# A change to a kernel

A Trainium2 kernel in raw Bass. Each change is traced through the code before it is run; then its result is given, and at the end why.

## The inputs

From the reference program:

~~~python
kernel_name = 'mk_cond_resid_d4_seqx_r4_20ee24'
~~~

The reference program's inputs, by name, type and shape:

~~~text
x: float32 [4, 512, 512]
cond_2048: float32 [4, 512]
L0_cond_W_emb: float32 [512, 1024]
L0_cond_b_emb: float32 [1024]
L0_cond_g_norm: float32 [512]
L0_cond_W_qkv: float32 [512, 1536]
L0_cond_g_q: float32 [32]
L0_cond_g_k: float32 [32]
L0_cond_W_out: float32 [512, 512]
L1_cond_W_ih: float32 [512, 1536]
L1_cond_W_hh: float32 [512, 1536]
L1_cond_b_ih: float32 [1536]
L1_cond_b_hh: float32 [1536]
L3_cond_b: float32 [512]
~~~

## The kernel

This version passes the check below. Parts that the changes do not touch are left out, as marked.

~~~python
import concourse.bass as bass
from concourse import mybir
from contextlib import ExitStack
F32 = mybir.dt.float32
ALU = mybir.AluOpType
ACT = mybir.ActivationFunctionType
AX = mybir.AxisListType
B, T, D, HEADS = 4, 512, 512, 16
P = 128
C = D // P
NG = 4
DH = D // HEADS
TAPS = B
PAD = TAPS - 1
TP = T + PAD
TB = T // P
NI = C * B
EPS = 1e-6
R_COND, R_GN, R_B3, R_BES, R_BEH, R_BI, R_BH, R_GQ, R_GK = 0, 4, 5, 6, 7, 8, 11, 14, 15
class Queue:
    def __init__(self, sem):
        self.sem, self.items, self.at, self.dmas = sem, [], {}, []
    def add(self, name, waits, fn, dmas=1):
        assert name not in self.at, name
        self.items.append((name, waits, fn))
        self.at[name] = len(self.items)
        self.dmas.append(dmas)
    def run(self, eng, passes, apart=None):
        if isinstance(self.sem, list):
            for sem, n in zip(self.sem, self.dmas):
                eng.sem_inc(sem, 16 * n)
        else:
            eng.sem_inc(self.sem, len(self.items))
        if passes == 1:
            self.one_pass(eng, 0, apart, alone=True)
        else:
            with eng.Fori(0, passes) as it:
                self.one_pass(eng, it, apart)
    def one_pass(self, eng, it, apart, alone=False):
        passed = {}
        for i, (name, waits, fn) in enumerate(self.items):
            for w in waits:
                q, other, before = w if len(w) == 3 else (*w, False)
# ... lines 44 to 48 left out
                else:
# ... lines 50 to 54 left out
                    sem, value = q.sem, it * total + (total + n)
                eng.wait_ge(sem, value)
                if apart is not None:
                    eng.sem_inc(apart, 1)
            done = fn(eng, it)
            if isinstance(self.sem, list):
                for d in done:
                    d.then_inc(self.sem[i], 16)
                assert len(done) == self.dmas[i]
            else:
                done.then_inc(self.sem, 1)
def regroup(src, dst):
    return (src.rearrange("p (g c j) -> p c g j", g=NG, c=C), dst.rearrange("p (c g j) -> p c g j", g=NG, c=C))
def load_rows(eng, dst, src):
    rows = src.rearrange("(g c j) n -> g j c n", g=NG, c=C)
    return [eng.dma_start(dst[32 * g:32 * g + 32], rows[g]) for g in range(NG)]
def build(nc, x, cond, W_emb, b_emb, g_norm, W_qkv, g_q, g_k, W_out, W_ih, W_hh, b_ih, b_hh, b3, out):
    with ExitStack() as ctx:
        def sb(name, shape):
            return ctx.enter_context(nc.sbuf_tensor(name, shape, F32))
        def sem(name):
            return ctx.enter_context(nc.semaphore(name))
        bank = [ctx.enter_context(nc.psum_tensor(f"bank{i}", [P, 512], F32)) for i in range(8)]
        whh = sb("whh", [P, C, 3 * D])
        seq = sb("seq", [P, NI, TP])
        ident = sb("ident", [P, P])
        vecT = sb("vecT", [P, C, 32])
        bias_g = sb("bias_g", [P, 3, C])
        tap = sb("tap", [P, TAPS, NI, 2])
        b3x = sb("b3x", [P, NI, 2])
        arena = sb("arena", [P, 48 * (T + 1)])
        arena2 = sb("arena2", [P, NI * TP])
        gi = arena[:].rearrange("p (t i) -> p t i", i=48)
        seq2 = arena2[:].rearrange("p (i t) -> p i t", i=NI)
        wih = arena2[:, 0:C * 3 * D].rearrange("p (c n) -> p c n", c=C)
        at = [0]
        def take(n):
            at[0] += n
            assert at[0] <= 48 * T
            return arena[:, at[0] - n:at[0]]
        wqkv = take(C * 3 * D).rearrange("p (c n) -> p c n", c=C)
# ... lines 96 to 109 left out
        NP = 8
# ... lines 111 to 120 left out
        seq5 = seq[:].rearrange("p (h b c) t -> p h b c t", h=2, b=B)
        def seq_at(c, b):
            return seq5[:, c // 2, bass.ds(b, 1), c % 2, PAD:TP]
        NS, QK, SS, OB = 3, 5, 6, 7
        OBANK = [1, 4, 6, 5]
        LAG = 3
        NM = HEADS * TB
        MC = NG * TB
        wq = wqkv.rearrange("p k (s c n) -> p k s c n", s=3, c=C)
        wo = wout.rearrange("p k (c n) -> p k c n", c=C)
        def phase(name, batches, attend, prepare):
# ... lines 132 to 134 left out
            first = batches[0]
            def following(b):
                return b + (first + 1)
            def own(b):
                return b + first
            def load_x():
                qs_.add("x", [(qa, "xp3", True), (qa, "sq3", True)],
                        lambda e, b: [e.dma_start(x_nat, xv[bass.ds(following(b), 1)].rearrange("a p t n -> p (a t) n"))])
            def scale_now():
                qv.add("cur", [(qv, f"mod{C - 1}")], lambda e, b: e.tensor_copy(
                    cur, modT[:].rearrange("p s c b -> p (s c) b")[:, :, bass.ds(following(b), 1)]
                    .rearrange("p (s c) b -> p s (c b)", s=2)))
# ... lines 147 to 152 left out
            def group(t):
                def copy(e, b):
                    src, dst = regroup(x_nat[:, t, :], xp[:, t, :])
                    return e.activation(dst, src, ACT.Copy)
                qa.add(f"xp{t}", [(qs_, "x"), (qg, "o23", True)], copy)
            def transposes(e, dst, c):
                for t in range(TB):
                    last = e.transpose(dst[:, 128 * t:128 * t + 128], xp[:, t, 128 * c:128 * c + 128], ident[:])
                return last
# ... lines 162 to 167 left out
            def scale_x(t):
                qv.add(f"xn{t}", [(qa, "rsx"), (qp, "tx3")],
                       lambda e, b: e.tensor_scalar(xp[:, t, :], xp[:, t, :], rsx[:, t:t + 1], None, ALU.mult))
# ... lines 171 to 185 left out
            def tiles_done(c):
                return (qp, f"S{MC * (c - 2) + MC - 1}") if c >= 2 else (
                    (qp, f"S{NM - 1}", True) if c else (qp, f"S{3 * MC - 1}"))
            def pbank(s):
                return QK if attend or s == 0 else OB
# ... lines 191 to 221 left out
            def mask(c, g):
                qg.add(f"qm{c}{g}", [(qv, f"qn{c}"), (qv, f"maskn{NG - 1}"), tiles_done(c)],
                       lambda e, b: e.tensor_scalar(qm[:, c % 2, g, :], qn, maskn[:, g:g + 1], 1.0,
                                                    ALU.mult, ALU.mult))
            def before(q, name, m, n):
                return (q, f"{name}{m - n}") if m >= n else (q, f"{name}{NM + m - n}", True)
            def slot(m):
                return slice(m % NP, m % NP + 1)
            def products(m):
                c, g, t = m // MC, m // TB % NG, m % TB
                free = (qa, f"e{m - NS}") if m >= NS else (qv, "o10", True) if m == 1 else (qa, f"e{NM - 1}", True)
                qp.add(f"S{m}", [(qg, f"qm{c}3", c == 0), (qv, f"kn{c}", c == 0), free],
                       lambda e, b: e.matmul(bank[m % NS][:], qm[:, c % 2, g, 128 * t:128 * t + 128], kT[:, c % 2, :],
                                             start=True, stop=True))
                qv.add(f"mn{m}", [(qp, f"S{m}"), before(qa, "e", m, NP)],
                       lambda e, b: e.tensor_reduce(mn[:, slot(m)], bank[m % NS][:], AX.X, ALU.min))
# ... lines 238 to 263 left out
            def values(c):
# ... lines 265 to 273 left out
                qa.add(f"oe{c}", [(qp, f"pv{c}"), (qv, "o13", True)],
                       lambda e, b: e.activation(oT[:, c, :], bank[OB][:], ACT.Copy))
            def oproj(c, chunks):
                def products(e, b):
                    for k in chunks:
                        last = e.matmul(bank[OBANK[c]][:], wo[:, k, c], oT[:, k, :], start=k == 0, stop=k == C - 1)
                    return last
                return products
            def project_o_early(c):
                prior = ((qa, f"e{NM - 1}"), (qv, f"p{NM - 1}"))[c]
                qp.add(f"op{c}early", [(qa, "oe2"), prior], oproj(c, range(C - 1)))
            def project_o(c):
                prior = [[], [], [(qa, "kl0"), (qa, "kl3")], [(qv, "kn0"), (qv, "kn3")]][c]
                qp.add(f"op{c}", [(qa, "oe3")] + prior, oproj(c, range(C - 1 if c < 2 else 0, C)))
                tmp = xp[:, c, :]
                qv.add(f"o1{c}", [(qp, f"op{c}"), (qg, f"o2{c}", True)],
                       lambda e, b: e.tensor_tensor(tmp, bank[OBANK[c]][:], oT[:, c, :], ALU.add))
                qg.add(f"o2{c}", [(qv, f"o1{c}"), (qa, f"xr{c}", True)],
                       lambda e, b: e.tensor_tensor(seq_at(c, own(b)), seq_at(c, own(b)),
                                                    tmp.rearrange("p (a t) -> p a t", a=1), ALU.add))
# ... lines 294 to 310 left out
            def load_weights():
                qs_.add("wqkv", [], lambda e, b: load_rows(e, whh[:], W_qkv), NG)
                qs_.add("wout", [], lambda e, b: load_rows(e, v_nat, W_out), NG)
# ... lines 314 to 328 left out
            def modulation():
# ... lines 330 to 344 left out
                for c in range(C):
                    qv.add(f"mod{c}", [(qv, f"scale{c}")], lambda e, b, c=c: e.tensor_scalar(
                        modT[:, 0, c, :], modT[:, 0, c, :], vecT[:, c, R_GN:R_GN + 1], None, ALU.mult))
            def regroup_all(name, src, dst, queues, waits, order):
                for i in order:
                    a, d = regroup(src[:, i * D:i * D + D], dst[:, i * D:i * D + D])
                    if queues[i % len(queues)] is qa:
                        qa.add(f"{name}{i}", waits, lambda e, b, a=a, d=d: e.activation(d, a, ACT.Copy))
                    else:
                        qv.add(f"{name}{i}", waits, lambda e, b, a=a, d=d: e.tensor_copy(d, a))
            def flat(v):
                return v.rearrange("p c n -> p (c n)")
            def spread_vectors():
                for q in range(2):
                    qv.add(f"bias{q}", [(qv, "vecT")], lambda e, b, q=q: e.tensor_tensor(
                        bias_g[:, q, :], vecT[:, :, R_BI + q], vecT[:, :, R_BH + q], ALU.add))
# ... lines 361 to 441 left out
            if attend and not prepare:
                qs_.add("wih", [(qp, "k3")], lambda e, b: load_rows(e, wqkv, W_ih), NG)
                regroup_all("ih", flat(wqkv), flat(wih), (qa, qv), [(qs_, "wih"), (qp, "pv3")], range(3 * C))
            if attend:
# ... lines 446 to 448 left out
            with nc.Block() as block:
                @block.sync
                def _(e):
                    if attend and prepare:
                        for d in load_rows(e, whh[:], W_hh):
                            d.then_inc(s_whh, 16)
                    qs_.run(e, passes)
                    if not prepare:
                        e.wait_ge(s_whh, NG * 16)
                @block.scalar
                def _(e):
                    e.preload_act_table_set("natural_log_exp_and_others")
                    qw.run(e, passes)
                    qa.run(e, passes)
                @block.vector
                def _(e):
                    qv.run(e, passes)
                @block.gpsimd
                def _(e):
                    qg.run(e, passes, apart=s_apart)
                @block.tensor
                def _(e):
                    qp.run(e, passes)
# ... lines 472 to 474 left out
        phase("most", list(range(B - 1)), attend=True, prepare=True)
        phase("last", [B - 1], attend=True, prepare=False)
        ga, gv, gp = Queue(sem("gi_act")), Queue(sem("gi_dve")), Queue(sem("gi_pe"))
        wi = wih.rearrange("p k (q c n) -> p k q c n", q=3, c=C)
        gi6 = arena[:, 0:48 * T].rearrange("p (t q h b c) -> p t q h b c", q=3, h=2, b=B, c=2)
        for i in range(3 * C):
            q, c = i // C, i % C
            def prod(e, b, i=i, q=q, c=c):
                for k in range(C):
                    last = e.matmul(bank[i % 6][:], wi[:, k, q, c], seq_at(k, b), start=k == 0, stop=k == C - 1)
                return last
            qe = (ga, gv)[i % 2]
            gp.add(f"g{i}", [(qe, f"g{i - 6}") if i >= 6 else (qe, f"g{i + 6}", True)], prod)
            dst = gi6[:, :, q, c // 2, :, c % 2]
            if i % 2 == 0:
                ga.add(f"g{i}", [(gp, f"g{i}")], lambda e, b, i=i, q=q, c=c, dst=dst: e.activation(
                    dst[:, :, bass.ds(b, 1)], bank[i % 6][:].rearrange("p (t a) -> p t a", a=1), ACT.Identity,
                    bias=bias_g[:, q, c:c + 1]))
            else:
                gv.add(f"g{i}", [(gp, f"g{i}")], lambda e, b, i=i, q=q, c=c, dst=dst: e.tensor_scalar(
                    dst[:, :, bass.ds(b, 1)], bank[i % 6][:].rearrange("p (t a) -> p t a", a=1),
                    bias_g[:, q, c:c + 1], None, ALU.add))
        with nc.Block() as block:
            @block.tensor
            def _(e):
                gp.run(e, B)
            @block.scalar
            def _(e):
                ga.run(e, B)
            @block.vector
            def _(e):
                gv.run(e, B)
        used = [0]
        prob_flat = prob[:].rearrange("p a t -> p (a t)")
        def tile(shape):
            n = 1
            for d in shape[1:]:
                n *= d
            used[0] += n
            assert used[0] <= NP * T
            v = prob_flat[:, used[0] - n:used[0]]
            return v if len(shape) == 2 else v.rearrange("p (a b) -> p a b", a=shape[1])
        hb = tile([P, 2, 4 * NI])
        tr_rz = tile([P, 2, P])
        s_rz_ = tile([P, 2 * NI])
        gin = tile([P, 2, 2 * NI])
        r_d0 = tile([P, 3 * NI])
        n_d1 = tile([P, 2, 3 * 64])
        scA = tile([P, 3 * NI])
        m_d0 = tile([P, 4 * NI])
        z_d1 = tile([P, 4 * NI])
        prd = tile([P, 2, TAPS * NI * 2])
        st = {n: sem(n) for n in ("s_clear", "s_h", "s_rz", "s_n", "s_tr", "s_sum", "s_sig", "s_pre", "s_gi",
                                  "s_tanh", "s_x3", "s_pool")}
        RZ, BN = ((0, 0), (1, 2)), (3, 4)
        N_CLEAR = 23
        def every(ap, n):
            return ap.rearrange("p (i s) -> p i s", s=n)
        def of_half(tile_, h, w):
            return tile_[:, w * h:w * h + w]
        OB0, NOB, NNAT = 5, 3, 6
        POOL_OPS = 9
# ... lines 537 to 541 left out
        def out_turn(e):
            for i, (t, b) in enumerate(units):
                if b == 0:
                    e.wait_ge(st["s_pool"], POOL_OPS * (P // 2) * (t + 1))
                if i >= NOB:
                    e.wait_ge(s_nat[(i - NOB) % 2], (i - NOB) // 2 + 1)
                for c in range(C):
                    last = e.transpose(
                        bank[OB0 + i % NOB][:].rearrange("p (g c j) -> p g c j", g=NG, c=C)[:, :, c, :],
                        seq5[:, c // 2, b, c % 2, P * t:P * t + P], ident[:])
                last.then_inc(s_turned, 1)
        def out_copy(e, odd, copy):
            for i in range(odd, len(units), 2):
                if i >= NNAT:
                    e.wait_ge(s_store[i % NNAT], 16 * (i // NNAT))
                e.wait_ge(s_turned, i + 1)
                copy(nat[:, i % NNAT, :], bank[OB0 + i % NOB][:]).then_inc(s_nat[odd], 1)
        def out_store(e):
            for i, (t, b) in enumerate(units):
                e.wait_ge(s_nat[i % 2], i // 2 + 1)
                e.dma_start(out[b, P * t:P * t + P, :], nat[:, i % NNAT, :]).then_inc(s_store[i % NNAT], 16)
            for i in range(NNAT):
                e.wait_ge(s_store[i], 16 * len(range(i, len(units), NNAT)))
        with nc.Block() as block:
            @block.sync
            def _(e):
                out_store(e)
            @block.vector
            def _(e):
                c = st["s_clear"]
                for v in (r_d0[:], m_d0[:], n_d1[:], bank[0][:, 0:P], bank[1][:, 0:P], bank[2][:, 0:P],
                          bank[3][:, 0:64], bank[4][:, 0:64], seq2[:, :, 0:PAD], gi[:, T, :]):
                    e.memset(v, 0.0).then_inc(c, 1)
                e.memset(z_d1[:], -1.0).then_inc(c, 1)
                e.wait_ge(c, 11)
                e.memset(every(z_d1[:], 4)[:, :, 0], 0.0).then_inc(c, 1)
                e.memset(every(r_d0[:], 3)[:, :, 1], 1.0).then_inc(c, 1)
                for h in range(2):
                    for b in range(B):
                        e.tensor_copy(n_d1[:, h, 6 * b:6 * b + 6].rearrange("p (i s) -> p i s", s=3)[:, :, 1],
                                      vecT[:, 2 * h:2 * h + 2, R_BH + 2]).then_inc(c, 1)
                for h in range(2):
                    src = vecT[:, 2 * h:2 * h + 2, 0:B].rearrange("p c b -> p b c")
                    dst = [of_half(v, h, 2 * NI).rearrange("p (b c s) -> p b c s", b=B, c=2)
                           for v in (hb[:, 0, :], m_d0)]
                    e.tensor_copy(dst[0][:, :, :, 3], src)
                    e.tensor_copy(dst[1][:, :, :, 2], src).then_inc(c, 1)
                e.wait_ge(c, N_CLEAR)
                with e.Fori(0, T // 2) as it:
                    for u in range(2):
                        t = it * 2 + u
                        t1 = e.snap(t + 1)
                        half = (e.snap(2 * t + 1), e.snap(2 * t + 2))
                        turned = [e.snap(4 * t + i) for i in (1, 2, 3, 4)]
                        h4 = e.snap(2 * t + 4)
                        now = e.snap(t + PAD)
                        def turn_rz(h):
                            e.wait_ge(st["s_rz"], half[h])
                            e.transpose(tr_rz[:, h, :].rearrange("p (q i c) -> p q c i", c=2, q=2),
                                        bank[RZ[h][u]][:, 0:P].rearrange("p (q c i) -> p q c i", q=2, c=2)
                                        ).then_inc(st["s_tr"], 1)
                        def add_input(h):
                            e.wait_ge(st["s_tr"], turned[(0, 2)[h]])
                            e.tensor_tensor(of_half(s_rz_, h, NI).rearrange("p (q i) -> p q i", q=2),
                                            tr_rz[:, h, :].rearrange("p (q i) -> p q i", q=2)[:, :, 0:8],
                                            gin[:, u, :].rearrange("p (q h i) -> p h q i", q=2, h=2)[:, h],
                                            ALU.add).then_inc(st["s_sum"], 1)
                        def turn_n(h):
                            e.wait_ge(st["s_n"], half[h])
                            e.transpose(n_d1[:, h, :].rearrange("p (i c s) -> p c i s", c=2, s=3)[:, :, :, 0],
                                        bank[BN[h]][:, 0:64].rearrange("p (c i) -> p c i", c=2)
                                        ).then_inc(st["s_tr"], 1)
                        def scan_a(h):
                            e.wait_ge(st["s_tr"], turned[(1, 3)[h]])
                            e.wait_ge(st["s_sig"], half[h])
                            e.tensor_tensor_scan(of_half(scA, h, 24), of_half(r_d0, h, 24), n_d1[:, h, 0:24], 0.0,
                                                 ALU.mult, ALU.add).then_inc(st["s_pre"], 1)
                        def scan_b(h):
                            e.wait_ge(st["s_tanh"], half[h])
                            e.tensor_tensor_scan(of_half(hb[:, 1 - u, :], h, 2 * NI), of_half(m_d0, h, 2 * NI),
                                                 of_half(z_d1, h, 2 * NI), 0.0, ALU.subtract, ALU.mult
                                                 ).then_inc(st["s_h"], 1)
                        turn_rz(0)
                        e.wait_ge(st["s_gi"], t1)
                        add_input(0)
                        turn_n(0)
                        scan_a(0)
                        turn_rz(1)
                        scan_b(0)
                        add_input(1)
                        turn_n(1)
                        scan_a(1)
                        scan_b(1)
                        e.wait_ge(st["s_h"], h4)
                        e.tensor_tensor(seq[:, :, bass.ds(now, 1)], seq[:, :, bass.ds(now, 1)],
                                        every(hb[:, 1 - u, :], 4)[:, :, 3:4], ALU.add).then_inc(st["s_x3"], 1)
                out_copy(e, 1, lambda d, s: e.tensor_copy(d, s))
            @block.scalar
            def _(e):
                e.wait_ge(st["s_clear"], N_CLEAR)
                e.preload_act_table_set("sigmoid_and_others")
                n_in = n_d1[:, :, 0:24].rearrange("p h (i s) -> p h i s", s=3)[:, :, :, 2]
                e.sem_inc(st["s_h"], 2)
                def bring(t, u):
                    e.activation(gin[:, u:u + 1, :], gi[:, bass.ds(t, 1), 0:2 * NI], ACT.Copy)
                    e.activation(n_in, gi[:, bass.ds(t, 1), 2 * NI:3 * NI].rearrange("p a (h i) -> p (a h) i", h=2),
                                 ACT.Copy).then_inc(st["s_gi"], 1)
                bring(0, 0)
                with e.Fori(0, T // 2) as it:
                    for u in range(2):
                        t = it * 2 + u
                        half = (e.snap(2 * t + 1), e.snap(2 * t + 2))
                        h4, following = e.snap(2 * t + 4), e.snap(t + 1)
                        for h in range(2):
                            e.wait_ge(st["s_sum"], half[h])
                            e.activation(every(of_half(r_d0, h, 24), 3)[:, :, 2], of_half(s_rz_, h, NI)[:, 0:8],
                                         ACT.Sigmoid).then_inc(st["s_sig"], 1)
                            e.activation(every(of_half(z_d1, h, 2 * NI), 4)[:, :, 2], of_half(s_rz_, h, NI)[:, 8:16],
                                         ACT.Sigmoid)
                            e.wait_ge(st["s_pre"], half[h])
                            pre = every(of_half(scA, h, 24), 3)[:, :, 2:3]
                            dst = of_half(m_d0, h, 2 * NI).rearrange("p (i a s) -> p i a s", a=2, s=2)
                            e.activation(dst[:, :, :, 1], pre.broadcast_to([P, 8, 2]), ACT.Tanh, scale=-1.0
                                         ).then_inc(st["s_tanh"], 1)
                        bring(following, 1 - u)
                        e.wait_ge(st["s_h"], h4)
                        e.activation(every(m_d0[:], 4)[:, :, 2], every(hb[:, 1 - u, :], 4)[:, :, 3], ACT.Copy)
                out_copy(e, 0, lambda d, s: e.activation(d, s, ACT.Copy))
            @block.tensor
            def _(e):
                e.wait_ge(st["s_clear"], N_CLEAR)
                wv = whh[:].rearrange("p c (q G n) -> p c q G n", q=3, G=NG)
                with e.Fori(0, T // 2) as it:
                    for u in range(2):
                        t = it * 2 + u
                        half = (e.snap(2 * t + 1), e.snap(2 * t + 2))
                        hv = hb[:, u, :].rearrange("p (h b c s) -> p h b c s", h=2, c=2, s=4)
                        def products(dst, gates, h, chunks):
                            n = (gates.stop - gates.start) * 64
                            for k in chunks:
                                for G in range(NG):
                                    last = e.matmul(bank[dst][32 * G:32 * G + B, 0:n], hv[:, k // 2, :, k % 2, 3],
                                                    wv[:, k, gates, G, 64 * h:64 * h + 64],
                                                    start=k == 0, stop=k == C - 1)
                            return last
                        rz, n = slice(0, 2), slice(2, 3)
                        e.wait_ge(st["s_h"], half[0])
                        products(RZ[0][u], rz, 0, (0, 1))
                        products(BN[0], n, 0, (0, 1))
                        products(RZ[1][u], rz, 1, (0,))
                        e.wait_ge(st["s_h"], half[1])
                        products(RZ[0][u], rz, 0, (2, 3)).then_inc(st["s_rz"], 1)
                        products(BN[0], n, 0, (2, 3)).then_inc(st["s_n"], 1)
                        products(RZ[1][u], rz, 1, (1, 2, 3)).then_inc(st["s_rz"], 1)
                        products(BN[1], n, 1, range(C)).then_inc(st["s_n"], 1)
                out_turn(e)
            @block.gpsimd
            def _(e):
                e.wait_ge(st["s_clear"], N_CLEAR)
                s = st["s_pool"]
                def wait(sem_, n):
                    e.wait_ge(sem_, n)
                    e.sem_inc(s_apart, 1)
                with e.Fori(0, T // 2) as it:
                    t = e.snap(it * 2)
                    t3 = e.snap(it * 2 + PAD)
                    wait(st["s_x3"], it * 2 + 2)
                    def conv(src, n):
                        for k in range(TAPS):
                            w = 2 * NI
                            last = e.tensor_tensor(prd[:, 0, w * k:w * k + w].rearrange("p (i s) -> p i s", s=2),
                                                   tap[:, k], src[:, :, bass.ds(t + k, 2)], ALU.mult)
                        last.then_inc(s, 1)
                        wait(s, it * POOL_OPS + n)
                        e.tensor_tensor(prd[:, 1, 0:64], prd[:, 0, 0:64], prd[:, 0, 64:128], ALU.add).then_inc(s, 1)
                        wait(s, it * POOL_OPS + n + 1)
                        e.tensor_tensor(prd[:, 1, 64:96], prd[:, 1, 0:32], prd[:, 1, 32:64], ALU.add).then_inc(s, 1)
                        wait(s, it * POOL_OPS + n + 2)
                    part = prd[:, 1, 64:96].rearrange("p (i s) -> p i s", s=2)
                    conv(seq, 1)
                    e.tensor_tensor(seq2[:, :, bass.ds(t3, 2)], seq[:, :, bass.ds(t3, 2)], part, ALU.add).then_inc(s, 1)
                    wait(s, it * POOL_OPS + 4)
                    conv(seq2, 5)
                    e.tensor_tensor(prd[:, 1, 96:128].rearrange("p (i s) -> p i s", s=2), part, b3x[:], ALU.add).then_inc(s, 1)
                    wait(s, it * POOL_OPS + 8)
                    e.tensor_tensor(seq[:, :, bass.ds(t, 2)], seq2[:, :, bass.ds(t3, 2)],
                                    prd[:, 1, 96:128].rearrange("p (i s) -> p i s", s=2), ALU.add).then_inc(s, 1)
                    wait(s, it * POOL_OPS + 9)
_INS = ['x', 'cond_2048', 'L0_cond_W_emb', 'L0_cond_b_emb', 'L0_cond_g_norm', 'L0_cond_W_qkv', 'L0_cond_g_q',
        'L0_cond_g_k', 'L0_cond_W_out', 'L1_cond_W_ih', 'L1_cond_W_hh', 'L1_cond_b_ih', 'L1_cond_b_hh', 'L3_cond_b']
def kernel(**inputs):
# ... lines 733 to 737 left out
    for name in _INS:
        a = np.ascontiguousarray(inputs[name])
        arrays[f"in_{name}"] = a
        args.append(nc.dram_tensor(f"in_{name}", a.shape, mybir.dt.from_np(a.dtype), kind="ExternalInput").ap())
    args.append(nc.dram_tensor("out_0", (B, T, D), F32, kind="ExternalOutput").ap())
# ... lines 743 to 746 left out
~~~

## The check

Each version is built for the chip and then run in the instruction-level simulator with its race detector on. The run must end, and the outputs must be finite and agree with the reference within bounds. A version can fail by a data race, a semaphore race, a deadlock, NaN or inf, wrong values, a read of memory that it has not written, or a refusal by the build. The simulator fills memory that was never written with NaN and refuses most reads of bytes that still belong to an earlier tile.

## Change 1, to the kernel above

~~~diff
--- before.py
+++ after.py
@@ -441,7 +441,6 @@
                     f(*args)
             if attend and not prepare:
                 qs_.add("wih", [(qp, "k3")], lambda e, b: load_rows(e, wqkv, W_ih), NG)
-                regroup_all("ih", flat(wqkv), flat(wih), (qa, qv), [(qs_, "wih"), (qp, "pv3")], range(3 * C))
             if attend:
                 for c in range(C):
                     project_o(c)
@@ -474,36 +473,88 @@
         phase("first", [-1], attend=False, prepare=True)
         phase("most", list(range(B - 1)), attend=True, prepare=True)
         phase("last", [B - 1], attend=True, prepare=False)
-        ga, gv, gp = Queue(sem("gi_act")), Queue(sem("gi_dve")), Queue(sem("gi_pe"))
-        wi = wih.rearrange("p k (q c n) -> p k q c n", q=3, c=C)
-        gi6 = arena[:, 0:48 * T].rearrange("p (t q h b c) -> p t q h b c", q=3, h=2, b=B, c=2)
-        for i in range(3 * C):
-            q, c = i // C, i % C
-            def prod(e, b, i=i, q=q, c=c):
-                for k in range(C):
-                    last = e.matmul(bank[i % 6][:], wi[:, k, q, c], seq_at(k, b), start=k == 0, stop=k == C - 1)
-                return last
-            qe = (ga, gv)[i % 2]
-            gp.add(f"g{i}", [(qe, f"g{i - 6}") if i >= 6 else (qe, f"g{i + 6}", True)], prod)
-            dst = gi6[:, :, q, c // 2, :, c % 2]
-            if i % 2 == 0:
-                ga.add(f"g{i}", [(gp, f"g{i}")], lambda e, b, i=i, q=q, c=c, dst=dst: e.activation(
-                    dst[:, :, bass.ds(b, 1)], bank[i % 6][:].rearrange("p (t a) -> p t a", a=1), ACT.Identity,
-                    bias=bias_g[:, q, c:c + 1]))
-            else:
-                gv.add(f"g{i}", [(gp, f"g{i}")], lambda e, b, i=i, q=q, c=c, dst=dst: e.tensor_scalar(
-                    dst[:, :, bass.ds(b, 1)], bank[i % 6][:].rearrange("p (t a) -> p t a", a=1),
-                    bias_g[:, q, c:c + 1], None, ALU.add))
+        SLOT, RING, HALF = 384, 16, 8
+        w_ih = wqkv
+        gi_n = arena[:, 6144:6144 + (T + 1) * NI].rearrange("p (t i) -> p t i", i=NI)
+        stg = arena[:, 14352:14352 + 2 * NG * SLOT].rearrange("p (s g n) -> p s g n", s=2, g=NG)
+        bias_rz = arena[:, 17424:17424 + 2 * D].rearrange("p (q n) -> p q n", q=2)
+        ring = arena[:, 18448:18448 + RING * SLOT].rearrange("p (s n) -> p s n", s=RING)
+        bias_hh = arena2[:, 0:2 * D].rearrange("p (q n) -> p q n", q=2)
+        w_n = arena2[:, 2 * D:2 * D + C * D].rearrange("p (k n) -> p k n", k=C)
+        gi_d = nc.dram_tensor("gi_d", (B, T, NG, SLOT), F32).ap()
+        gi_units = [(t, b) for t in range(TB) for b in range(B)]
+        g_bias, g_sum = sem("g_bias"), sem("g_sum")
+        g_rz, g_n = sem("g_rz"), sem("g_n")
+        g_add, g_act, g_wn = sem("g_add"), sem("g_act"), sem("g_wn")
+        g_store = [sem("g_store0"), sem("g_store1")]
+        NB = 3
+        def broadcast(v):
+            return v.rearrange("(a n) -> a n", a=1).broadcast_to([P, v.shape[0]])
         with nc.Block() as block:
+            @block.sync
+            def _(e):
+                e.dma_start(bias_rz.rearrange("p q n -> p (q n)"), broadcast(b_ih[0:2 * D])).then_inc(g_bias, 16)
+                e.dma_start(bias_hh.rearrange("p q n -> p (q n)"), broadcast(b_hh[0:2 * D])).then_inc(g_bias, 16)
+                for i in range(2):
+                    for g in range(NG):
+                        e.dma_start(stg[:, i, g, 0:256].rearrange("p (h a n) -> p h a n", h=2, a=2)[:, :, 1, :],
+                                    broadcast(b_hh[2 * D + P * g:2 * D + P * g + P]).rearrange("p (h n) -> p h n", h=2)
+                                    ).then_inc(g_bias, 16)
+                for i, (t, b) in enumerate(gi_units):
+                    e.wait_ge(g_add, 2 * i + 2)
+                    e.dma_start(gi_d[b, P * t:P * t + P].rearrange("t g n -> t (g n)"),
+                                stg[:, i % 2].rearrange("p g n -> p (g n)")).then_inc(g_store[i % 2], 16)
+                for i in range(2):
+                    e.wait_ge(g_store[i], 16 * len(range(i, len(gi_units), 2)))
             @block.tensor
             def _(e):
-                gp.run(e, B)
+                for i, (t, b) in enumerate(gi_units):
+                    rows = slice(PAD + P * t, PAD + P * t + P)
+                    for q in range(2):
+                        u = 2 * i + q
+                        if u >= NB:
+                            e.wait_ge(g_add, u - NB + 1)
+                        for k in range(C):
+                            last = e.matmul(bank[u % NB][:], seq5[:, k // 2, b, k % 2, rows], w_ih[:, k, q * D:q * D + D],
+                                            start=k == 0, stop=k == C - 1)
+                        last.then_inc(g_rz, 1)
+                    c, u = b, i
+                    if u >= NB:
+                        e.wait_ge(g_act, u - NB + 1)
+                    if u == 0:
+                        e.wait_ge(g_wn, C)
+                    for k in range(C):
+                        last = e.matmul(bank[NB + u % NB][:], w_n[:, k, P * c:P * c + P], seq5[:, k // 2, :, k % 2, rows],
+                                        start=k == 0, stop=k == C - 1)
+                    last.then_inc(g_n, 1)
+            @block.vector
+            def _(e):
+                e.wait_ge(g_bias, 16 * (2 + 2 * NG))
+                e.tensor_tensor(bias_rz, bias_rz, bias_hh, ALU.add).then_inc(g_sum, 1)
+                e.memset(ring.rearrange("p s n -> p (s n)"), 0.0)
+                e.memset(gi_n[:, T, :], 0.0)
+                e.wait_ge(g_sum, 1)
+                for i, (t, b) in enumerate(gi_units):
+                    if i >= 2:
+                        e.wait_ge(g_store[i % 2], 16 * (i // 2))
+                    for q in range(2):
+                        u = 2 * i + q
+                        dst = (stg[:, i % 2, :, 0:256].rearrange("p g (h a n) -> p g h a n", h=2, a=2)[:, :, :, 0, :],
+                               stg[:, i % 2, :, 256:SLOT].rearrange("p g (h n) -> p g h n", h=2))[q]
+                        e.wait_ge(g_rz, u + 1)
+                        e.tensor_tensor(dst, bank[u % NB][:].rearrange("p (g h n) -> p g h n", g=NG, h=2),
+                                        bias_rz[:, q, :].rearrange("p (g h n) -> p g h n", g=NG, h=2), ALU.add
+                                        ).then_inc(g_add, 1)
             @block.scalar
             def _(e):
-                ga.run(e, B)
-            @block.vector
-            def _(e):
-                gv.run(e, B)
+                for k in range(C):
+                    src, dst = regroup(w_ih[:, k, 2 * D:3 * D], w_n[:, k])
+                    e.activation(dst, src, ACT.Copy).then_inc(g_wn, 1)
+                for i, (t, c) in enumerate(gi_units):
+                    e.wait_ge(g_n, i + 1)
+                    dst = gi_n[:, P * t:P * t + P, :].rearrange("p t (h b c) -> p h c b t", h=2, b=B)[:, c // 2, c % 2]
+                    e.activation(dst, bank[NB + i % NB][:].rearrange("p (b t) -> p b t", b=B), ACT.Identity,
+                                 bias=bias_g[:, 2, c:c + 1]).then_inc(g_act, 1)
         used = [0]
         prob_flat = prob[:].rearrange("p a t -> p (a t)")
         def tile(shape):
@@ -513,26 +564,28 @@
             used[0] += n
             assert used[0] <= NP * T
             v = prob_flat[:, used[0] - n:used[0]]
-            return v if len(shape) == 2 else v.rearrange("p (a b) -> p a b", a=shape[1])
-        hb = tile([P, 2, 4 * NI])
-        tr_rz = tile([P, 2, P])
-        s_rz_ = tile([P, 2 * NI])
-        gin = tile([P, 2, 2 * NI])
-        r_d0 = tile([P, 3 * NI])
-        n_d1 = tile([P, 2, 3 * 64])
-        scA = tile([P, 3 * NI])
-        m_d0 = tile([P, 4 * NI])
-        z_d1 = tile([P, 4 * NI])
+            if len(shape) == 2:
+                return v
+            if len(shape) == 3:
+                return v.rearrange("p (a b) -> p a b", a=shape[1])
+            return v.rearrange("p (a b c) -> p a b c", a=shape[1], b=shape[2])
+        HW, NH = 36, NI // 2
+        hb = tile([P, 2, 2, HW])
+        trn = tile([P, 2, 2, P])
+        trz = tile([P, 2, 64])
+        r_d0 = tile([P, 2, 2 * NH])
+        pre = tile([P, 2, 2 * NH])
+        z_d1 = tile([P, 2, 4 * NH])
+        zero = tile([P, P])
         prd = tile([P, 2, TAPS * NI * 2])
-        st = {n: sem(n) for n in ("s_clear", "s_h", "s_rz", "s_n", "s_tr", "s_sum", "s_sig", "s_pre", "s_gi",
-                                  "s_tanh", "s_x3", "s_pool")}
-        RZ, BN = ((0, 0), (1, 2)), (3, 4)
-        N_CLEAR = 23
-        def every(ap, n):
-            return ap.rearrange("p (i s) -> p i s", s=n)
-        def of_half(tile_, h, w):
-            return tile_[:, w * h:w * h + w]
-        OB0, NOB, NNAT = 5, 3, 6
+        st = {n: sem(n) for n in ("s_clear", "s_open", "s_h", "s_rn", "s_z", "s_tr", "s_sig", "s_pre",
+                                  "s_tanh", "s_seed_rn", "s_seed_z", "s_x3", "s_pool")}
+        s_ring = [sem("s_ring0"), sem("s_ring1")]
+        RN, RZ = (0, 1), (2, 3)
+        N_CLEAR = 9
+        def h_of(u, h):
+            return hb[:, u, h, 0:4 * NH].rearrange("p (i s) -> p i s", s=4)[:, :, 3]
+        OB0, NOB, NNAT = 4, 4, 6
         POOL_OPS = 9
         nat = arena[:, 0:NNAT * D].rearrange("p (i n) -> p i n", i=NNAT)
         units = [(i // B, i % B) for i in range(TB * B)]
@@ -562,138 +615,164 @@
                 e.dma_start(out[b, P * t:P * t + P, :], nat[:, i % NNAT, :]).then_inc(s_store[i % NNAT], 16)
             for i in range(NNAT):
                 e.wait_ge(s_store[i], 16 * len(range(i, len(units), NNAT)))
+        def load_ring(e, half, first):
+            for g in range(NG):
+                e.dma_start(ring[32 * g:32 * g + B, HALF * half:HALF * half + HALF, :],
+                            gi_d[:, bass.ds(first, HALF), g, :]).then_inc(s_ring[half], 16)
         with nc.Block() as block:
             @block.sync
             def _(e):
+                for half in range(2):
+                    load_ring(e, half, HALF * half)
+                with e.Fori(1, T // RING) as it:
+                    for half in range(2):
+                        e.wait_ge(st["s_seed_z"], it * (2 * RING) + 2 * HALF * (half - 1))
+                        load_ring(e, half, it * RING + HALF * half)
+                e.sem_inc(s_ring[0], 16 * NG)
                 out_store(e)
             @block.vector
             def _(e):
                 c = st["s_clear"]
-                for v in (r_d0[:], m_d0[:], n_d1[:], bank[0][:, 0:P], bank[1][:, 0:P], bank[2][:, 0:P],
-                          bank[3][:, 0:64], bank[4][:, 0:64], seq2[:, :, 0:PAD], gi[:, T, :]):
+                for v in (hb.rearrange("p u h w -> p (u h w)"), r_d0, zero, seq2[:, :, 0:PAD],
+                          trn.rearrange("p h q w -> p (h q w)")):
                     e.memset(v, 0.0).then_inc(c, 1)
-                e.memset(z_d1[:], -1.0).then_inc(c, 1)
-                e.wait_ge(c, 11)
-                e.memset(every(z_d1[:], 4)[:, :, 0], 0.0).then_inc(c, 1)
-                e.memset(every(r_d0[:], 3)[:, :, 1], 1.0).then_inc(c, 1)
+                e.memset(z_d1, -1.0).then_inc(c, 1)
+                e.wait_ge(c, 6)
+                e.memset(z_d1.rearrange("p h (i s) -> p (h i) s", s=4)[:, :, 0], 0.0).then_inc(c, 1)
                 for h in range(2):
-                    for b in range(B):
-                        e.tensor_copy(n_d1[:, h, 6 * b:6 * b + 6].rearrange("p (i s) -> p i s", s=3)[:, :, 1],
-                                      vecT[:, 2 * h:2 * h + 2, R_BH + 2]).then_inc(c, 1)
-                for h in range(2):
-                    src = vecT[:, 2 * h:2 * h + 2, 0:B].rearrange("p c b -> p b c")
-                    dst = [of_half(v, h, 2 * NI).rearrange("p (b c s) -> p b c s", b=B, c=2)
-                           for v in (hb[:, 0, :], m_d0)]
-                    e.tensor_copy(dst[0][:, :, :, 3], src)
-                    e.tensor_copy(dst[1][:, :, :, 2], src).then_inc(c, 1)
+                    e.tensor_copy(h_of(0, h).rearrange("p (b c) -> p b c", b=B),
+                                  vecT[:, 2 * h:2 * h + 2, 0:B].rearrange("p c b -> p b c")).then_inc(c, 1)
                 e.wait_ge(c, N_CLEAR)
+                e.sem_inc(st["s_h"], 2)
                 with e.Fori(0, T // 2) as it:
                     for u in range(2):
                         t = it * 2 + u
-                        t1 = e.snap(t + 1)
                         half = (e.snap(2 * t + 1), e.snap(2 * t + 2))
-                        turned = [e.snap(4 * t + i) for i in (1, 2, 3, 4)]
                         h4 = e.snap(2 * t + 4)
                         now = e.snap(t + PAD)
-                        def turn_rz(h):
-                            e.wait_ge(st["s_rz"], half[h])
-                            e.transpose(tr_rz[:, h, :].rearrange("p (q i c) -> p q c i", c=2, q=2),
-                                        bank[RZ[h][u]][:, 0:P].rearrange("p (q c i) -> p q c i", q=2, c=2)
+                        def turn_rn(h):
+                            e.wait_ge(st["s_rn"], half[h])
+                            e.transpose(trn[:, h].rearrange("p q (i c s) -> p q c i s", c=2, s=2)[:, :, :, :, 0],
+                                        bank[RN[h]][:, 0:P].rearrange("p (q c i) -> p q c i", q=2, c=2)
                                         ).then_inc(st["s_tr"], 1)
-                        def add_input(h):
-                            e.wait_ge(st["s_tr"], turned[(0, 2)[h]])
-                            e.tensor_tensor(of_half(s_rz_, h, NI).rearrange("p (q i) -> p q i", q=2),
-                                            tr_rz[:, h, :].rearrange("p (q i) -> p q i", q=2)[:, :, 0:8],
-                                            gin[:, u, :].rearrange("p (q h i) -> p h q i", q=2, h=2)[:, h],
-                                            ALU.add).then_inc(st["s_sum"], 1)
-                        def turn_n(h):
-                            e.wait_ge(st["s_n"], half[h])
-                            e.transpose(n_d1[:, h, :].rearrange("p (i c s) -> p c i s", c=2, s=3)[:, :, :, 0],
-                                        bank[BN[h]][:, 0:64].rearrange("p (c i) -> p c i", c=2)
+                        def turn_z(h):
+                            e.wait_ge(st["s_z"], half[h])
+                            e.transpose(trz[:, h].rearrange("p (i c) -> p c i", c=2),
+                                        bank[RZ[h]][:, 0:64].rearrange("p (c i) -> p c i", c=2)
                                         ).then_inc(st["s_tr"], 1)
-                        def scan_a(h):
-                            e.wait_ge(st["s_tr"], turned[(1, 3)[h]])
+                        def scan_n(h):
                             e.wait_ge(st["s_sig"], half[h])
-                            e.tensor_tensor_scan(of_half(scA, h, 24), of_half(r_d0, h, 24), n_d1[:, h, 0:24], 0.0,
+                            e.tensor_tensor_scan(pre[:, h], r_d0[:, h], trn[:, h, 1, 0:2 * NH], 0.0,
                                                  ALU.mult, ALU.add).then_inc(st["s_pre"], 1)
-                        def scan_b(h):
+                        def scan_h(h):
                             e.wait_ge(st["s_tanh"], half[h])
-                            e.tensor_tensor_scan(of_half(hb[:, 1 - u, :], h, 2 * NI), of_half(m_d0, h, 2 * NI),
-                                                 of_half(z_d1, h, 2 * NI), 0.0, ALU.subtract, ALU.mult
-                                                 ).then_inc(st["s_h"], 1)
-                        turn_rz(0)
-                        e.wait_ge(st["s_gi"], t1)
-                        add_input(0)
-                        turn_n(0)
-                        scan_a(0)
-                        turn_rz(1)
-                        scan_b(0)
-                        add_input(1)
-                        turn_n(1)
-                        scan_a(1)
-                        scan_b(1)
+                            e.tensor_tensor_scan(hb[:, 1 - u, h, 0:4 * NH], hb[:, u, h, 1:4 * NH + 1], z_d1[:, h], 0.0,
+                                                 ALU.subtract, ALU.mult).then_inc(st["s_h"], 1)
+                        turn_rn(0)
+                        turn_z(0)
+                        scan_n(0)
+                        turn_rn(1)
+                        scan_h(0)
+                        turn_z(1)
+                        scan_n(1)
+                        scan_h(1)
                         e.wait_ge(st["s_h"], h4)
-                        e.tensor_tensor(seq[:, :, bass.ds(now, 1)], seq[:, :, bass.ds(now, 1)],
-                                        every(hb[:, 1 - u, :], 4)[:, :, 3:4], ALU.add).then_inc(st["s_x3"], 1)
+                        e.tensor_tensor(seq[:, :, bass.ds(now, 1)].rearrange("p (h i) t -> p h (i t)", h=2),
+                                        seq[:, :, bass.ds(now, 1)].rearrange("p (h i) t -> p h (i t)", h=2),
+                                        hb[:, 1 - u, :, 0:4 * NH].rearrange("p h (i s) -> p h i s", s=4)[:, :, :, 3],
+                                        ALU.add).then_inc(st["s_x3"], 1)
                 out_copy(e, 1, lambda d, s: e.tensor_copy(d, s))
             @block.scalar
             def _(e):
                 e.wait_ge(st["s_clear"], N_CLEAR)
                 e.preload_act_table_set("sigmoid_and_others")
-                n_in = n_d1[:, :, 0:24].rearrange("p h (i s) -> p h i s", s=3)[:, :, :, 2]
-                e.sem_inc(st["s_h"], 2)
-                def bring(t, u):
-                    e.activation(gin[:, u:u + 1, :], gi[:, bass.ds(t, 1), 0:2 * NI], ACT.Copy)
-                    e.activation(n_in, gi[:, bass.ds(t, 1), 2 * NI:3 * NI].rearrange("p a (h i) -> p (a h) i", h=2),
-                                 ACT.Copy).then_inc(st["s_gi"], 1)
-                bring(0, 0)
-                with e.Fori(0, T // 2) as it:
-                    for u in range(2):
-                        t = it * 2 + u
+                n_in = trn[:, :, 1, 0:2 * NH].rearrange("p h (i s) -> p h i s", s=2)[:, :, :, 1]
+                def bring(t):
+                    e.activation(n_in, gi_n[:, bass.ds(t, 1), :].rearrange("p a (h i) -> p (a h) i", h=2), ACT.Copy)
+                def seed_rn(h, s):
+                    e.activation(bank[RN[h]][:, 0:P], ring[:, s, P * h:P * h + P], ACT.Copy).then_inc(st["s_seed_rn"], 1)
+                def seed_z(h, s):
+                    e.activation(bank[RZ[h]][:, 0:64], ring[:, s, 256 + 64 * h:256 + 64 * h + 64], ACT.Copy
+                                 ).then_inc(st["s_seed_z"], 1)
+                e.wait_ge(st["s_open"], 1)
+                e.wait_ge(s_ring[0], 16 * NG)
+                for h in range(2):
+                    seed_rn(h, 0)
+                for h in range(2):
+                    seed_z(h, 0)
+                bring(0)
+                with e.Fori(0, T // RING) as it:
+                    for v in range(RING):
+                        u = v % 2
+                        t = it * RING + v
+                        s = (v + 1) % RING
                         half = (e.snap(2 * t + 1), e.snap(2 * t + 2))
-                        h4, following = e.snap(2 * t + 4), e.snap(t + 1)
-                        for h in range(2):
-                            e.wait_ge(st["s_sum"], half[h])
-                            e.activation(every(of_half(r_d0, h, 24), 3)[:, :, 2], of_half(s_rz_, h, NI)[:, 0:8],
+                        turned = [e.snap(4 * t + i) for i in (1, 2, 3, 4)]
+                        following = e.snap(t + 1)
+                        def reset(h):
+                            e.wait_ge(st["s_tr"], turned[2 * h])
+                            e.activation(r_d0[:, h].rearrange("p (i s) -> p i s", s=2)[:, :, 1],
+                                         trn[:, h, 0, 0:2 * NH].rearrange("p (i s) -> p i s", s=2)[:, :, 0],
                                          ACT.Sigmoid).then_inc(st["s_sig"], 1)
-                            e.activation(every(of_half(z_d1, h, 2 * NI), 4)[:, :, 2], of_half(s_rz_, h, NI)[:, 8:16],
+                        def update(h):
+                            e.wait_ge(st["s_tr"], turned[2 * h + 1])
+                            e.activation(z_d1[:, h].rearrange("p (i s) -> p i s", s=4)[:, :, 2], trz[:, h, 0:NH],
                                          ACT.Sigmoid)
+                        def minus_n(h):
                             e.wait_ge(st["s_pre"], half[h])
-                            pre = every(of_half(scA, h, 24), 3)[:, :, 2:3]
-                            dst = of_half(m_d0, h, 2 * NI).rearrange("p (i a s) -> p i a s", a=2, s=2)
-                            e.activation(dst[:, :, :, 1], pre.broadcast_to([P, 8, 2]), ACT.Tanh, scale=-1.0
-                                         ).then_inc(st["s_tanh"], 1)
-                        bring(following, 1 - u)
-                        e.wait_ge(st["s_h"], h4)
-                        e.activation(every(m_d0[:], 4)[:, :, 2], every(hb[:, 1 - u, :], 4)[:, :, 3], ACT.Copy)
+                            e.activation(hb[:, u, h, 2:2 + 4 * NH].rearrange("p (i a s) -> p i a s", a=2, s=2)[:, :, :, 0],
+                                         pre[:, h].rearrange("p (i s) -> p i s", s=2)[:, :, 1:2].broadcast_to([P, NH, 2]),
+                                         ACT.Tanh, scale=-1.0).then_inc(st["s_tanh"], 1)
+                        if s % HALF == 0:
+                            e.wait_ge(s_ring[s // HALF], (it + (1 if s else 2)) * (16 * NG))
+                        reset(0)
+                        seed_rn(0, s)
+                        update(0)
+                        minus_n(0)
+                        reset(1)
+                        seed_rn(1, s)
+                        update(1)
+                        minus_n(1)
+                        seed_z(0, s)
+                        seed_z(1, s)
+                        bring(following)
                 out_copy(e, 0, lambda d, s: e.activation(d, s, ACT.Copy))
             @block.tensor
             def _(e):
                 e.wait_ge(st["s_clear"], N_CLEAR)
+                for b in RN + RZ:
+                    for G in range(NG):
+                        last = e.matmul(bank[b][32 * G:32 * G + B, 0:P], zero[:, 0:B], zero, start=True, stop=True)
+                last.then_inc(st["s_open"], 1)
                 wv = whh[:].rearrange("p c (q G n) -> p c q G n", q=3, G=NG)
                 with e.Fori(0, T // 2) as it:
                     for u in range(2):
                         t = it * 2 + u
                         half = (e.snap(2 * t + 1), e.snap(2 * t + 2))
-                        hv = hb[:, u, :].rearrange("p (h b c s) -> p h b c s", h=2, c=2, s=4)
-                        def products(dst, gates, h, chunks):
-                            n = (gates.stop - gates.start) * 64
-                            for k in chunks:
+                        def products(dst, gates, h, k2):
+                            n = len(range(3)[gates]) * 64
+                            for k in (2 * k2, 2 * k2 + 1):
+                                hv = h_of(u, k // 2).rearrange("p (b c) -> p b c", c=2)[:, :, k % 2]
                                 for G in range(NG):
-                                    last = e.matmul(bank[dst][32 * G:32 * G + B, 0:n], hv[:, k // 2, :, k % 2, 3],
+                                    last = e.matmul(bank[dst[h]][32 * G:32 * G + B, 0:n], hv,
                                                     wv[:, k, gates, G, 64 * h:64 * h + 64],
-                                                    start=k == 0, stop=k == C - 1)
+                                                    start=False, stop=k2 == 1 and k == C - 1, skip_group_check=True)
                             return last
-                        rz, n = slice(0, 2), slice(2, 3)
+                        rn, z = slice(0, 3, 2), slice(1, 2)
+                        e.wait_ge(st["s_seed_rn"], half[0])
                         e.wait_ge(st["s_h"], half[0])
-                        products(RZ[0][u], rz, 0, (0, 1))
-                        products(BN[0], n, 0, (0, 1))
-                        products(RZ[1][u], rz, 1, (0,))
+                        products(RN, rn, 0, 0)
+                        e.wait_ge(st["s_seed_rn"], half[1])
+                        products(RN, rn, 1, 0)
                         e.wait_ge(st["s_h"], half[1])
-                        products(RZ[0][u], rz, 0, (2, 3)).then_inc(st["s_rz"], 1)
-                        products(BN[0], n, 0, (2, 3)).then_inc(st["s_n"], 1)
-                        products(RZ[1][u], rz, 1, (1, 2, 3)).then_inc(st["s_rz"], 1)
-                        products(BN[1], n, 1, range(C)).then_inc(st["s_n"], 1)
+                        products(RN, rn, 0, 1).then_inc(st["s_rn"], 1)
+                        e.wait_ge(st["s_seed_z"], half[0])
+                        products(RZ, z, 0, 0)
+                        products(RZ, z, 0, 1).then_inc(st["s_z"], 1)
+                        products(RN, rn, 1, 1).then_inc(st["s_rn"], 1)
+                        e.wait_ge(st["s_seed_z"], half[1])
+                        products(RZ, z, 1, 0)
+                        products(RZ, z, 1, 1).then_inc(st["s_z"], 1)
                 out_turn(e)
             @block.gpsimd
             def _(e):
~~~

### Trace

1. Diff inventory.
   - Phase "last": `regroup_all("ih", ...)` goes. The `wih` load into `wqkv` (arena 0:6144) stays.
   - Input-gate block: Queues `ga/gv/gp` go. New views are `w_ih`, `gi_n`, `stg`, `bias_rz`, `ring`, `bias_hh`, `w_n`, with DRAM `gi_d`. New semaphores are `g_*`. Banks used are 0-2 and 3-5.
   - Tiles: `hb` [P,2,2,36], `trn`, `trz`, `r_d0`, `pre`, `z_d1`, `zero`. `N_CLEAR` is 9, and output banks are 4-7.
   - Sync: `load_ring` with `s_ring[0..1]`, plus a trailing `sem_inc`.
   - Vector: `turn_rn/turn_z/scan_n/scan_h`. Scalar: seeds PSUM. Tensor: opens the bits, then `start=False`.

2. Arena extents. `gi_n` is 6144 + 513*16 = 14352. `stg` adds 3072, giving 17424. `bias_rz` adds 1024, giving 18448. `ring` adds 6144, giving 24592, and the arena has 48*513 = 24624 elements. In `arena2`, `bias_hh` takes 0:1024 and `w_n` 1024:3072 of 8240. None of these overlaps `w_ih` at 0:6144.

3. Layout of the r/z product. Stationary is 128 time rows, moving is 512 natural columns (g c j). The add puts r at (h, a=0, n) and z at 256 + (h n). The bias DMA puts b_hn at a=1. A slot then reads r|n for h=0 at 0:128, r|n for h=1 at 128:256, and z after that. `seed_rn` reads `P*h`, and `seed_z` reads `256 + 64*h`. They match. The n product yields channels (g j) by (b t), and `gi_n` takes it at [c//2, c%2]. Shapes agree.

4. Waits inside that block. At u=3 tensor waits for `g_add` 1, and bank 0 was read by add 0. At u=31 it waits for 29. For n, u=3 waits for `g_act` 1. Slot reuse: i=2 waits for `g_store[0]` 16, and i=15 waits for `g_store[1]` 112. Bias DMAs: 2 + 8 = 10, and vector waits for 160. All hold.

5. Who completes `w_ih` before its first read? The only writer is
   `qs_.add("wih", [(qp, "k3")], lambda e, b: load_rows(e, wqkv, W_ih), NG)`.
   Its completion semaphore rises by 16 per DMA. The only printed wait on it was the deleted `[(qs_, "wih"), (qp, "pv3")]`. Sync's tail has `if not prepare: e.wait_ge(s_whh, NG * 16)`, a different semaphore. The next block starts with `regroup(w_ih[:, k, 2 * D:3 * D], w_n[:, k])` on scalar, which waits on nothing. Tensor's first matmul with `w_ih[:, k, q * D:q * D + D]` also waits on nothing at u=0; `g_wn` orders only `w_n`. `g_bias` counts other DMAs, and tensor does not wait on it.

6. Could the block boundary close it? The Trainium skill's DMA page says issuing order gives no completion order, and only the full semaphore increment means the data has landed. A barrier of engines that have issued their work is not that increment. The explicit `s_whh` wait and the explicit store waits at block ends show DMAs being completed by hand. Lines 446-448 and 472-473 are left out, so a further wait there cannot be excluded. On the printed lines the accesses are unordered.

7. Clears: five memsets, then `z_d1` makes 6, one zeroing makes 7, two copies make 9. This equals `N_CLEAR`. `s_h` gets 2 from vector, and h4 = 2t+4 = 2 + 2(t+1). Fine.

8. State scan. data0 is `hb[u,h,1:33]`: group i sees 4i+1, 4i+2, 4i+3, 4i+4. `minus_n` writes 2+4i and 4+4i, and h sits at 4i+3. Multipliers are 0, -1, z, -1, giving 0, n, (h-n)z, n+z(h-n). Position 32 lies inside width 36 and is cleared. The arithmetic is right. The reset scan gives hn, then r*hn + gi_n.

9. PSUM seeding. Does a matmul with `start=False` add to a ScalarE write? The PSUM page of the Trainium skill says it does where the bit is set, and the engine write leaves bits alone. `zero` matmuls with `start=True` set columns 0:128 in banks 0-3 and end with `s_open`, which scalar awaits. Nothing clears those banks afterwards; output uses 4-7. `seed_rn(h, s)` follows `s_tr` 4t+1 or 4t+3, after the transpose has read the bank, and tensor waits for `s_seed_rn` 2t+1 / 2t+2. No bank meets two engines. All 128 partitions are seeded, with `ring` zeroed beyond the loaded rows.

10. Reuse of `trn`, `trz` and `n_in`. `bring(following)` runs after both `s_pre` waits. The next `turn_rn` on vector follows its `s_sig` wait, and `turn_z` follows `s_tanh`. At t=511 `bring` reads row 512, which is zeroed.

11. Ring trips. it=1, half 0 waits for `s_seed_z` 16, half 1 for 32: slots 0-7 and 8-15 are consumed. Scalar at v=7 waits for `s_ring[1]` 64(it+1), and at v=15 for `s_ring[0]` 64(it+2). The last wait is 33*64 = 2112; loads supply 32*64 = 2048, and `e.sem_inc(s_ring[0], 16 * NG)` the rest.

12. Is that last increment ordered with earlier waits? At it=30, v=15 scalar waits for 2048, meant for the last half-0 load. Sync passes 31*32 = 992 for half 1 once t=494 is done, issues it, and increments at once without waiting for half 0's DMAs. So 31*64 + 64 = 2048 can be reached with that load in flight. This is a second fault, a semaphore race, near the end of the recurrence.

13. Ranking. The unordered read of `w_ih` in the input-gate block is met first and holds on every schedule, since no printed wait orders it. The `s_ring[0]` increment comes about 495 steps later. The forecast is a data race on the `W_ih` load, with the semaphore race next if an unprinted line completes that load.

Verdict before the run: it fails with a data race (chance of passing: 13 in 100).

### Result

The version failed with a data race.

~~~text
RaceCondition: Single-core race (core 0)
READ(arena) without proper synchronization with prior op WRITE(arena) that updates last_load0 to 80, but this READ only waited on last_load0 >= 0. The prior op is SDMA packets on HWDGE queue of SP (qSPDynamicHW) engines 0,1,2,3,4,5,6,7,8,9,10,11,12,13,14,15 (#38 on engine 0).
Prior Instruction I-3555 :  SP DMACopy wait:S[last_pe]>=248 out=[dt.float32@arena_set:[[24624, 32], [1536, 4], [1, 1536]]] in=[dt.float32@in_L1_cond_W_ih_set:[[1536, 32], [49152, 4], [1, 1536]]] queue=qSPDynamicHW mode=Copy oob_is_err=True cce_op=AluOpType.bypass single_packet=False ant_dge_precooked=True  update:S[last_load0]+=16
Current Instruction I-5144 :  PE Matmult out=[dt.float32@bank0_set:[[512, 128], [1, 512]]] in=[dt.float32@arena_set:[[24624, 128], [1, 512]], dt.float32@seq_set+3:[[8240, 128], [1, 128]]] start_tensor_calc=True stop_tensor_calc=False tile_size=(128, 128) tile_position=(0, 0) 
~~~

## Trying a fix

Steps 5 and 6 found this: SP I-3555 loads W_ih, PE I-5144 reads it having waited for 0. `last_load0` is 64 at the start, 80 after one DMA and 128 after four, so sync must await 128. Step 12's `s_ring[0]` increment likewise can run before its loads land.

~~~diff
--- before.py
+++ after.py
@@ -455,4 +455,5 @@
                     if not prepare:
                         e.wait_ge(s_whh, NG * 16)
+                        e.wait_ge(qs_.sem[qs_.at["wih"] - 1], 2 * NG * 16)
                 @block.scalar
                 def _(e):
@@ -629,4 +630,5 @@
                         e.wait_ge(st["s_seed_z"], it * (2 * RING) + 2 * HALF * (half - 1))
                         load_ring(e, half, it * RING + HALF * half)
+                e.wait_ge(s_ring[0], 16 * NG * (T // RING))
                 e.sem_inc(s_ring[0], 16 * NG)
                 out_store(e)
~~~

Sync reaches the end of phase "last" only after all four W_ih loads, as it already does for W_hh, so the next block reads landed data. The extra ring increment now follows the 2048 that scalar's wait counts; those loads depend on nothing later, so no deadlock arises. The remaining risk is a left-out line or a hidden fault in the new recurrence, such as PSUM accumulation onto the seeds; its waits and counts recount correctly. Chance of passing: 77 in 100.

The patched version passed the check.

The pass confirms that awaiting 128 on `last_load0` cures the W_ih race; no chip run was made. The first hunk gives up the overlap of the load's tail with the next block's opening, such as its bias DMAs; waits in tensor and scalar before their first `w_ih` reads would keep it. The `s_ring[0]` hunk was not run alone: it orders the increment after the counted loads, but the pass does not prove it was needed.

## Why change 1 failed

The Trainium skill's DMA page gives the rule: only the full semaphore increment shows that data has landed. Before the change, the `(qs_, "wih")` wait of the deleted `regroup_all("ih", ...)` line protected the load, and the products read its copy in `wih`. On a chip nothing orders the data before the direct read, so stale arena bytes could be multiplied, although the load may often finish in time (not run).

The trace in hindsight. The forecast was right. Step 5 decided it, by following the deleted `(qs_, "wih")` wait to the unguarded first matmul. Step 6 allowed for a wait in left-out lines; the result shows that none ordered the load. Step 12's second fault was never shown by a run, since the first run stopped earlier and the patched version holds the increment back. Its numbers recount: 31 * 64 + 64 = 2048 equals the wait at it=30, v=15. There the increment was ordered neither after that wait nor after the DMA increments it counts. In the patched version it comes after all 32 * 64 = 2048 of them.

To carry over. When a change deletes the step that consumed a DMA load and reads the loaded buffer directly, check that every new reader is ordered after a wait for the load's full semaphore count, the queue's initial `sem_inc` included; the wait may stand on the reader's engine or on another engine that the reader is ordered after.
